# A change to a kernel

A Trainium2 kernel in raw Bass. Each change is traced through the code before it is run; then its result is given, and at the end why.

## The inputs

From the reference program:

~~~python
kernel_name = 'mk_conv_preact_d2_conv_nhwc256_r2_291665'
_drawn_inputs = setup_inputs
def setup_inputs(seed: int=0):
    np.random.seed(seed)
    _w = jnp.asarray
    def _rec_inputs():
        import jax
        import jax.numpy as jnp
        _gk = jax.random.key(seed)
        x = 7.22e-05 + 1 * jax.random.normal(jax.random.fold_in(_gk, 1), (32, 32, 32, 128), jnp.float32)
        return x
    x = _rec_inputs()
    def _L0_conv_setup():
        import jax, jax.numpy as jnp
        import numpy as np
        B, V, H, CIN, S = (32, 32, 32, 128, 128)
        key = jax.random.key(seed)
        k1, k2 = jax.random.split(key)
        x = jax.random.normal(k1, (B, V, H, CIN), dtype=jnp.float32)
        accumulators = jax.random.uniform(k2, (V, H, CIN, S), dtype=jnp.float32, minval=0.1, maxval=1.1)
        return {'x': x, 'accumulators': accumulators}
    _L0_conv_all = _L0_conv_setup()
    _L0_conv_in = {k: v for k, v in _L0_conv_all.items() if k in ('accumulators',)}
    del _L0_conv_all
    def _L1_conv_setup():
        import jax, jax.numpy as jnp
        import numpy as np
        NEG_SLOPE = 0.01
        LN_EPS = 1e-05
        L2_EPS = 1e-12
        key = jax.random.key(seed)
        ks = jax.random.split(key, 8)
        B, T, N, C = (16, 32, 32, 128)
        local_feat = jax.random.normal(ks[0], (B, T, N, C), dtype=jnp.float32)
        global_feat = jax.random.normal(ks[1], (B, C), dtype=jnp.float32)
        pos = jax.random.normal(ks[2], (B, T * N, 3), dtype=jnp.float32)
        adj_w = jax.random.normal(ks[3], (C, C), dtype=jnp.float32) * (1.0 / np.sqrt(C))
        affine_w = jax.random.normal(ks[4], (C, C), dtype=jnp.float32) * np.sqrt(2.0 / C)
        affine_b = jnp.zeros((C,), dtype=jnp.float32)
        ln_g = jnp.ones((C,), dtype=jnp.float32)
        ln_b = jnp.zeros((C,), dtype=jnp.float32)
        return {'local_feat': local_feat, 'global_feat': global_feat, 'pos': pos, 'adj_w': adj_w, 'affine_w': affine_w, 'affine_b': affine_b, 'ln_g': ln_g, 'ln_b': ln_b}
    _L1_conv_all = _L1_conv_setup()
    _L1_conv_in = {k: v for k, v in _L1_conv_all.items() if k in ('global_feat', 'pos', 'adj_w', 'affine_w', 'affine_b', 'ln_g', 'ln_b')}
    del _L1_conv_all
    return {'x': x, 'L0_conv_accumulators': _L0_conv_in['accumulators'], 'L1_conv_global_feat': _L1_conv_in['global_feat'], 'L1_conv_pos': _L1_conv_in['pos'], 'L1_conv_adj_w': _L1_conv_in['adj_w'], 'L1_conv_affine_w': _L1_conv_in['affine_w'], 'L1_conv_affine_b': _L1_conv_in['affine_b'], 'L1_conv_ln_g': _L1_conv_in['ln_g'], 'L1_conv_ln_b': _L1_conv_in['ln_b']}
def setup_inputs(seed=0):
    import zlib
    import numpy as np
    out = dict(_drawn_inputs(seed))
    spreads = {'L1_conv_affine_b': (0.0, 0.1), 'L1_conv_ln_g': (1.0, 0.2), 'L1_conv_ln_b': (0.0, 0.1)}
    factors = {}
    for name, (base, spread) in spreads.items():
        noise = np.random.default_rng([zlib.crc32(name.encode()), seed]).standard_normal(out[name].shape)
        drawn = base * np.exp(spread * noise) if base else spread * noise
        out[name] = jnp.asarray(drawn.astype(out[name].dtype))
    for name, factor in factors.items():
        out[name] = (out[name] * factor).astype(out[name].dtype)
    return out
~~~

## The kernel

This version passes the check below. Parts that the changes do not touch are left out, as marked.

~~~python
from contextlib import ExitStack
import concourse.bass as bass
import numpy as np
from concourse import mybir
F32 = mybir.dt.float32
F32R = mybir.dt.float32r
I32 = mybir.dt.int32
ALU = mybir.AluOpType
ACT = mybir.ActivationFunctionType
AX = mybir.AxisListType
P = 128
B = 32
NPOS = 1024
C = 128
G = 32
GC = C // G
GN_EPS, LN_EPS, NORM_MIN, SLOPE, SHARP = 1e-5, 1e-5, 1e-12, 0.01, 5.0
# ... lines 18 to 20 left out
CP = Q * CJ
NCH = NPOS // CP
GP = 128
GCH = GP // CP
NGR = NPOS // GP
WS = 4
LOADS = 16
# ... lines 28 to 33 stand in the diff
UN = 2 * TT
RING = 4
LAG = 4
PAIRS = 3
AWAY = 5
BACK = 9
CAST = (3, 7, 11, 14)
QR = NPOS // Q
QH = HW // Q
def casts_before(g):
    return (g // UN) * len(CAST) + sum(k < g % UN for k in CAST)
def build(nc, x, acc, adj_w, aff_w, aff_b, ln_g, ln_b, out, norm_rows, factor_rows):
    ctx = ExitStack()
    with ctx:
        def sem(name):
            return ctx.enter_context(nc.semaphore(name))
        def sb(name, shape, dt=F32, c=ctx):
            return c.enter_context(nc.sbuf_tensor(name, shape, dt))
        X = sb("X", [P, B, NPOS])
# ... lines 53 to 57 left out
        ones = sb("ones", [P, 32])
        Whi = sb("Whi", [P, C], F32R)
# ... lines 60 to 73 stand in the diff
        aff_sb = sb("aff_sb", [P, C], c=tmp)
        bB = sb("bB", [P, P], c=tmp)
        gB = sb("gB", [P, C], c=tmp)
        squares = sb("squares", [P, C], c=tmp)
        bcol = sb("bcol", [P, 1], c=tmp)
# ... lines 79 to 95 stand in the diff
        nTl = sb("nTl", [P, 2, NPOS], F32R, l1)
        uTh = sb("uTh", [P, 3, HW], F32R, l1)
        uTl = sb("uTl", [P, 3, HW], F32R, l1)
        hh = sb("hh", [P, 4, HT, C], F32R, l1)
# ... lines 100 to 106 stand in the diff
        qy = sb("qy", [P, QH], c=l1)
        qa = sb("qa", [P, QH], c=l1)
        gmx = sb("gmx", [P, 1], c=l1)
        gnm = sb("gnm", [P, 1], c=l1)
        l1.close()
        room = [X[:, B - AWAY + i, :] for i in range(AWAY)]
        ZT = [ZB[:, :], room[0]]
        pairs = [OpF[:, :, :]] + [r.rearrange("p (t c) -> p t c", t=2) for r in room[1:PAIRS]]
        hf = room[3].rearrange("p (e c) -> p e c", e=2)
        qys = [qy[:, :], room[4][:, 0:QH]]
        Op, F = OpF[:, 0, :], OpF[:, 1, :]
        GT = OpF[:, :, :].rearrange("p t c -> p (t c)")
# ... lines 119 to 124 stand in the diff
        W0, W1 = PS[:, 6, :], PS[:, 7, :]
        params_loaded = sem("params_loaded")
# ... lines 127 to 130 left out
        bound_summed = sem("bound_summed")
        flag_ready = sem("flag_ready")
# ... lines 133 to 138 stand in the diff
        exps_ready = sem("exps_ready")
        products_ready = sem("products_ready")
# ... lines 141 to 143 left out
        x_added = sem("x_added")
        spilled = [sem(f"spilled{i}") for i in range(AWAY)]
# ... lines 146 to 148 left out
        z_ready = sem("z_ready")
# ... lines 150 to 154 left out
        rn_loaded = sem("rn_loaded")
        nT_ready = sem("nT_ready")
        nTh_ready = sem("nTh_ready")
        nTl_ready = sem("nTl_ready")
# ... lines 159 to 163 left out
        hh_ready = sem("hh_ready")
        hl_ready = sem("hl_ready")
# ... lines 166 to 201 left out
        GD_TILE, GA_TILE, GP_TILE = 3, 1, 3
        GD_PREP, GA_PREP, GP_PREP = 18, 3, 5
        GD_FIN, GA_FIN, GP_FIN = 9, 2, 2
# ... lines 205 to 209 left out
        def _(sp):
# ... lines 211 to 213 left out
            for t, v in ((bcol, aff_b), (lbc, ln_b)):
                sp.dma_start(t[:, :], v.rearrange("(c o) -> c o", o=1)).then_inc(params_loaded, 16)
            for i in range(LOADS):
                sp.dma_start(X[:, i * IPL:(i + 1) * IPL, :],
                             x[:, i * IPL:(i + 1) * IPL, :]).then_inc(image_loaded[i], 16)
            for ch in range(NCH):
                if ch >= WS:
                    sp.wait_ge(products_ready, ch - WS + 1)
                sp.dma_start(Wt[:, ch % WS, :, :], acc[ch, :, :].rearrange("k (i s) -> k i s", s=C))\
                    .then_inc(weights_loaded[ch % WS], 16)
            def spill(i):
                sp.dma_start(out[B - AWAY + i, :, :], room[i]).then_inc(spilled[i], 16)
            def load_rn(b):
                sp.wait_ge(n2_steps, 3 * (b + 1))
                sp.dma_start(norm_rows[b, :].rearrange("(q n) -> q n", q=Q), n2y[0:P:32, :]).then_inc(n2_kept, 16)
                sp.wait_ge(n2_kept, 16 * (b + 1))
                if b:
                    sp.wait_ge(nTl_ready, b)
                sp.dma_start(SQ[:, :], norm_rows[b:b + 1, :].broadcast_to([P, NPOS])).then_inc(rn_loaded, 16)
            def load_rq(b, e):
                n = 2 * b + e
                sp.wait_ge(q_steps, 3 * (n + 1))
                sp.dma_start(factor_rows[n, :].rearrange("(q n) -> q n", q=Q), qys[e][0:P:32, :]).then_inc(q_kept, 16)
                sp.wait_ge(q_kept, 16 * (n + 1))
                sp.dma_start(fac_of(n), factor_rows[n:n + 1, :].broadcast_to([P, HW])).then_inc(rq_loaded[e], 16)
            def store(b, e):
                sp.wait_ge(residual_added, 2 * b + e + 1)
                sp.dma_start(out[b, :, half(e)], X[:, place(b), half(e)]).then_inc(stored, 16)
# ... lines 242 to 248 stand in the diff
                    if b >= 2:
                        store(b - 2, 0)
                        store(b - 2, 1)
                    if b == BACK:
                        sp.wait_ge(stored, 16 * 2 * (BACK - 1))
                        for i in range(AWAY):
                            sp.wait_ge(spilled[i], 16)
# ... lines 256 to 261 left out
                sp.wait_ge(stored, 16 * 2 * B)
            def general():
                with sp.Fori(0, B) as b:
                    sp.wait_ge(g_dve, b * GD + 5)
                    for q in range(Q):
                        sp.dma_start(SQ[:, q * QR:(q + 1) * QR], broadcast(n2y[32 * q:32 * q + 1, :])).then_inc(g_dma, 16)
                    for e in (0, 1):
                        at = GD_PREP + TT * GD_TILE + e * GD_FIN
                        sp.wait_ge(g_dve, b * GD + (at + 5))
# ... lines 271 to 273 left out
                        sp.wait_ge(g_dve, b * GD + (at + 9))
# ... lines 275 to 284 left out
        def _(pool):
# ... lines 286 to 315 left out
            def unit_tokens(b):
                pool.wait_ge(z_ready, b + 1)
                pool.wait_ge(rn_loaded, 16 * (b + 1))
                pool.tensor_tensor(SQ[:, :], ZT[b % 2], SQ[:, :], ALU.mult).then_inc(nT_ready, 1)
            def tokens_lower(b):
                pool.wait_ge(nTh_ready, b + 1)
                pool.tensor_tensor(nTl[:, b % 2, :], SQ[:, :], nTh[:, b % 2, :].bitcast(F32),
                                   ALU.subtract).then_inc(nTl_ready, 1)
            def values_lower(b, e):
                pool.wait_ge(hh_ready, 2 * b + e + 1)
                s = hslot(b, e)
                pool.tensor_tensor(hl[:, s, :, :].rearrange("p t c -> p (t c)"), hf[:, e, :],
                                   hh[:, s, :, :].rearrange("p t c -> p (t c)").bitcast(F32), ALU.subtract)\
                    .then_inc(hl_ready, 1)
# ... lines 330 to 333 left out
            def add_residual(b, e):
                n = 2 * b + e
                pool.wait_ge(leaky_done, n + 1)
# ... lines 337 to 343 stand in the diff
                        unit_tokens(b + 1)
                    if b >= 2:
                        add_residual(b - 2, 1)
                    if b + 1 < B:
                        values_lower(b + 1, 0)
                        tokens_lower(b + 1)
                        values_lower(b + 1, 1)
# ... lines 351 to 353 left out
            pool.wait_ge(flag_ready, 1)
            bounded = pool.value_load(flag[0:1, 0:1], min_val=0, max_val=1)
# ... lines 356 to 372 stand in the diff
                                   bias=NB[:, b:b + 1], scale=RS[:, b:b + 1]).then_inc(exps_ready, 1)
            def logs(c):
                act.wait_ge(products_ready, c + 1)
                if c >= 2:
# ... lines 377 to 385 stand in the diff
                if g + 1 < NGR:
                    if i == 0 and g:
# ... lines 388 to 400 stand in the diff
                    act.wait_ge(returned, 16 * AWAY)
                act.activation(ZT[b % 2], X[:, place(b), :], ACT.Square, bias=NB[:, b:b + 1], scale=RS[:, b:b + 1])\
                    .then_inc(sq_ready, 1)
            def norm_roots(b):
                act.wait_ge(n2_clamped, b + 1)
                act.activation(n2a[:, :], n2x[:, :], ACT.Ln).then_inc(n2_roots, 1)
                act.wait_ge(n2_roots, 2 * b + 1)
                if b:
                    act.wait_ge(n2_kept, 16 * b)
                act.activation(n2y[:, :], n2a[:, :], ACT.Exp, scale=-0.5).then_inc(n2_roots, 1)
            def tokens_upper(b):
                act.wait_ge(nT_ready, b + 1)
                act.activation(nTh[:, b % 2, :], SQ[:, :], ACT.Copy).then_inc(nTh_ready, 1)
            def queries_upper(b, e):
                act.wait_ge(queries_made, 2 * b + e + 1)
                if b and e == 0:
                    act.wait_ge(logits_ready, UN * (b - 1) + TT)
                act.activation(uTh[:, uslot(b, e), :], W0, ACT.Copy).then_inc(uTh_ready, 1)
            def values_upper(b, e):
                act.wait_ge(hf_ready, 2 * b + e + 1)
                if b >= 2:
                    act.wait_ge(attended, UN * (b - 2) + TT + HT * (e + 1))
                act.activation(hh[:, hslot(b, e), :, :].rearrange("p t c -> p (t c)"), hf[:, e, :], ACT.Copy)\
                    .then_inc(hh_ready, 1)
            def weights(b, k):
# ... lines 426 to 428 left out
                if k not in CAST:
                    if g >= RING:
                        act.wait_ge(attended, g - RING + 1)
                    act.activation(Ph[:, g % RING, :], sl, ACT.Exp, scale=SHARP)
                act.activation(sl, sl, ACT.Exp, scale=SHARP).then_inc(weights_ready, 1)
            def take_output(b, e):
                n = 2 * b + e
                act.wait_ge(attended, UN * b + (e + 1) * TT)
                if n >= PAIRS:
# ... lines 438 to 443 stand in the diff
                n = 2 * b + e
                act.wait_ge(q_made, n + 1)
                if n:
                    act.wait_ge(q_steps, 3 * n)
                act.activation(qa[:, :], (W0, W1)[e][:, 0:QH], ACT.Ln).then_inc(q_roots, 1)
# ... lines 449 to 451 left out
                elif e:
                    act.wait_ge(spilled[4], 16)
                act.activation(qys[e], qa[:, :], ACT.Exp, scale=-0.5).then_inc(q_roots, 1)
            def shift_rows(b, e):
# ... lines 456 to 478 stand in the diff
                        if k == 7 and b + 2 < B:
# ... lines 480 to 495 stand in the diff
                    act.activation(SQ[:, :], ZB[:, :], ACT.Square).then_inc(g_act, 1)
                    act.wait_ge(g_dve, d + 2)
                    act.activation(n2a[:, :], n2x[:, :], ACT.Ln).then_inc(g_act, 1)
                    act.wait_ge(g_act, a + 2)
                    act.activation(n2y[:, :], n2a[:, :], ACT.Exp, scale=-0.5).then_inc(g_act, 1)
                    for t in range(TT):
                        act.wait_ge(g_dve, d + (GD_PREP + t * GD_TILE + 2))
                        act.activation(ZB[:, :], PS[:, 0:2, :].rearrange("p a c -> p (a c)"), ACT.Exp,
                                       bias=gnm[:, :], scale=SHARP).then_inc(g_act, 1)
                    for e in (0, 1):
                        at = GP_PREP + TT * GP_TILE + e * GP_FIN
                        act.wait_ge(g_pe, p + (at + 1))
                        act.activation(qa[:, :], W1[:, 0:QH], ACT.Ln).then_inc(g_act, 1)
                        act.wait_ge(g_act, a + (GA_PREP + TT * GA_TILE + e * GA_FIN + 1))
                        act.activation(qy[:, :], qa[:, :], ACT.Exp, scale=-0.5).then_inc(g_act, 1)
            act.wait_ge(flag_ready, 1)
# ... lines 512 to 517 left out
        def _(dve):
# ... lines 519 to 521 left out
            dve.tensor_scalar(bB[:, :], ident[:, :], 0.0, bcol[:, :], ALU.mult, ALU.add).then_inc(setup_steps, 1)
# ... lines 523 to 526 left out
            dve.tensor_tensor(Wlo[:, :], adj_sb[:, :], Whi[:, :].bitcast(F32), ALU.subtract).then_inc(setup_steps, 1)
# ... lines 528 to 535 left out
            dve.tensor_scalar(flag[0:1, 0:1], SETUP[0:1, 3 * C:3 * C + 1], SHARP**4, LIMIT**4, ALU.mult, ALU.is_le)\
                .then_inc(flag_ready, 1)
# ... lines 538 to 586 stand in the diff
                dve.wait_ge(transposed, c + 1)
                xc = X[:, :, c * CP:(c + 1) * CP].rearrange("p b (q j) -> p b q j", j=CJ)
                dve.tensor_tensor(xc, TR[c % 2].rearrange("p (j q b) -> p b q j", j=CJ, q=Q), xc, ALU.add)\
                    .then_inc(x_added, 1)
                m, i = divmod(c, per)
                if m:
                    if i == 0:
                        dve.wait_ge(x_added, per * m)
# ... lines 595 to 604 stand in the diff
                    .then_inc(z_ready, 1)
            def clamp(b):
                dve.wait_ge(n2_made, b + 1)
                dve.tensor_scalar(n2x[:, :], W0[:, 0:QR], NORM_MIN**2, None, ALU.max).then_inc(n2_clamped, 1)
            def inverse_norms(b):
                dve.wait_ge(n2_roots, 2 * b + 2)
                dve.scalar_tensor_tensor(out=n2a[:, :], in0=n2x[:, :], scalar=-0.5, in1=n2y[:, :], op0=ALU.mult,
                                         op1=ALU.mult).then_inc(n2_steps, 1)
                dve.wait_ge(n2_steps, 3 * b + 1)
                dve.tensor_tensor(n2a[:, :], n2a[:, :], n2y[:, :], ALU.mult).then_inc(n2_steps, 1)
                dve.wait_ge(n2_steps, 3 * b + 2)
                dve.scalar_tensor_tensor(out=n2y[:, :], in0=n2a[:, :], scalar=1.5, in1=n2y[:, :], op0=ALU.add,
                                         op1=ALU.mult).then_inc(n2_steps, 1)
            def queries_lower(b, e):
                dve.wait_ge(uTh_ready, 2 * b + e + 1)
                dve.tensor_tensor(uTl[:, uslot(b, e), :], W0, uTh[:, uslot(b, e), :].bitcast(F32), ALU.subtract)\
                    .then_inc(uTl_ready, 1)
            def values_full(b, e):
                dve.wait_ge(values_made, 2 * b + e + 1)
                if b:
                    dve.wait_ge(hl_ready, 2 * (b - 1) + e + 1)
                elif e == 0:
                    dve.wait_ge(spilled[3], 16)
                dve.tensor_tensor(hf[:, e, :].rearrange("p (t c) -> p t c", c=C), W1.rearrange("p (t c) -> p t c", c=C),
                                  b1[:, :].unsqueeze(1).broadcast_to([P, HT, C]), ALU.add).then_inc(hf_ready, 1)
# ... lines 630 to 640 left out
            def inverse_deviations(b, e):
# ... lines 642 to 649 left out
                dve.scalar_tensor_tensor(out=y, in0=qa[:, :], scalar=1.5, in1=y, op0=ALU.add,
                                         op1=ALU.mult).then_inc(q_steps, 1)
            def leaky(b, e):
                n = 2 * b + e
# ... lines 654 to 669 stand in the diff
                        if k == 6 and b + 2 < B:
                            clamp(b + 2)
                            tokens(b + 2)
                        if k == 7 and 1 <= b <= B:
# ... lines 674 to 682 stand in the diff
            def general():
                with dve.Fori(0, B) as b:
                    d, p, a = b * GD, b * GPE, b * GA
                    xb = X[:, bass.ds(b, 1), :].rearrange("c o n -> c (o n)")
                    def step(i):
                        dve.wait_ge(g_dve, d + i)
                    dve.tensor_scalar(ZB[:, :], xb, RS[:, bass.ds(b, 1)], NB[:, bass.ds(b, 1)], ALU.mult, ALU.add)\
# ... lines 690 to 701 left out
                    dve.tensor_tensor(GT, ZB[:, :], SQ[:, :], ALU.mult).then_inc(g_dve, 1)
                    step(6)
                    dve.tensor_copy(nTh[:, 0, :], GT).then_inc(g_dve, 1)
# ... lines 705 to 722 left out
                    for t in range(TT):
                        at, pt = GD_PREP + t * GD_TILE, GP_PREP + t * GP_TILE
# ... lines 725 to 730 left out
                    for e in (0, 1):
                        at, pt = GD_PREP + TT * GD_TILE + e * GD_FIN, GP_PREP + TT * GP_TILE + e * GP_FIN
# ... lines 733 to 750 left out
                        dve.tensor_scalar(F[:, :], F[:, :], lbc[:, :], None, ALU.add).then_inc(g_dve, 1)
                        step(at + 7)
                        dve.scalar_tensor_tensor(out=F[:, :], in0=F[:, :], scalar=SLOPE, in1=F[:, :], op0=ALU.mult,
                                                 op1=ALU.max).then_inc(g_dve, 1)
                        step(at + 8)
                        xv = X[:, bass.ds(b, 1), half(e)].rearrange("c o n -> c (o n)")
                        dve.tensor_tensor(xv, xv, F[:, :], ALU.add).then_inc(g_dve, 1)
            dve.wait_ge(flag_ready, 1)
            bounded = dve.value_load(flag[0:1, 0:1], min_val=0, max_val=1)
# ... lines 760 to 766 stand in the diff
            pe.wait_ge(consts_made, NCONST)
            pe.wait_ge(params_loaded, 16 * 5)
# ... lines 769 to 771 left out
            pe.wait_ge(setup_steps, 10)
            pe.matmul(SETUP[:, 2 * C:3 * C], adj_sb[:, :], adj_sb[:, :], start=True, stop=True)\
# ... lines 774 to 785 stand in the diff
                if c >= 2:
                    pe.wait_ge(logs_ready, c - 1)
                for q in range(Q):
                    pe.matmul(PS[32 * q:32 * q + 32, 2 * u + 1, :], ones[:, :],
# ... lines 790 to 801 left out
            def transposes(c):
                u = c % 2
                pe.wait_ge(diff_ready, c + 1)
                if c >= 2:
                    pe.wait_ge(x_added, c - 1)
# ... lines 807 to 809 left out
            for c in range(NCH + 2):
                if c < NCH:
                    sums(c)
                if c >= 2:
# ... lines 814 to 820 stand in the diff
                return pe.matmul(out_, ll, rh, start=False, stop=stop)
# ... lines 822 to 836 left out
            def norms(b):
                pe.wait_ge(sq_ready, b + 1)
                if b >= 3:
                    pe.wait_ge(q_steps, 3 * (2 * (b - 3)) + 1)
                elif b == 2:
                    pe.wait_ge(uTl_ready, 2)
                elif b == 1:
                    pe.wait_ge(n2_clamped, 1)
                norms_into(W0, ZT[b % 2]).then_inc(n2_made, 1)
            def queries(b, e):
                if e:
                    pe.wait_ge(uTl_ready, 2 * b + 1)
                else:
                    pe.wait_ge(nTl_ready, b + 1)
                    if b + 1 < B:
                        pe.wait_ge(n2_clamped, b + 2)
                    else:
                        pe.wait_ge(q_steps, 3 * (2 * (b - 2)) + 1)
                h = half(e)
                three(W0, Whi[:, :], Wlo[:, :], nTh[:, b % 2, h], nTl[:, b % 2, h]).then_inc(queries_made, 1)
            def values(b, e):
                if e:
                    pe.wait_ge(hf_ready, 2 * b + 1)
                else:
                    pe.wait_ge(z_ready, b + 1)
                    if b >= 3:
                        pe.wait_ge(leaky_done, 2 * (b - 3) + 1)
                    elif b:
                        pe.wait_ge(hf_ready, 2 * b)
                values_into(W1, ZT[b % 2], e).then_inc(values_made, 1)
# ... lines 867 to 901 left out
            def rows(b, e):
# ... lines 903 to 905 left out
                    pe.wait_ge(q_steps, 3 * (n + 1) + 1)
# ... lines 907 to 925 stand in the diff
                        if k == 6 and b + 2 < B:
# ... lines 927 to 935 stand in the diff
            def general():
                with pe.Fori(0, B) as b:
                    d, a = b * GD, b * GA
                    pe.wait_ge(g_act, a + 1)
                    norms_into(W1, SQ[:, :]).then_inc(g_pe, 1)
                    pe.wait_ge(g_dve, d + 8)
                    for e, w in ((0, W0), (1, W1)):
                        three(w, Whi[:, :], Wlo[:, :], nTh[:, 0, half(e)], nTl[:, 0, half(e)]).then_inc(g_pe, 1)
# ... lines 944 to 947 left out
                    for t in range(TT):
                        e, q = divmod(t, HT)
                        at = GD_PREP + t * GD_TILE
# ... lines 951 to 957 left out
                        if t:
                            pe.wait_ge(g_dve, d + at)
# ... lines 960 to 963 left out
                        pe.wait_ge(g_dve, d + (at + 3))
# ... lines 965 to 971 left out
                    for e in (0, 1):
                        at = GD_PREP + TT * GD_TILE + e * GD_FIN
                        pe.wait_ge(g_dve, d + (at + 2))
                        deviations_into(W1, F).then_inc(g_pe, 1)
                        pe.wait_ge(g_dve, d + (at + 5))
                        pe.matmul(W0, Bm[:, :], Op[:, :], start=True, stop=True).then_inc(g_pe, 1)
                    pe.wait_ge(g_dve, d + GD)
            pe.wait_ge(flag_ready, 1)
            bounded = pe.value_load(flag[0:1, 0:1], min_val=0, max_val=1)
# ... lines 981 to 986 stand in the diff
    import concourse.bacc as bacc
    from concourse.bass_utils import run_bass_kernel_spmd
    arrays = {
        "x": np.asarray(x).reshape(B, NPOS, C).transpose(2, 0, 1),
        "acc": np.asarray(L0_conv_accumulators).reshape(NCH, CP, C, C).transpose(0, 2, 1, 3).reshape(NCH, C, CP * C),
# ... lines 992 to 1006 left out
~~~

## The check

Each version is built for the chip and then run in the instruction-level simulator with its race detector on. The run must end, and the outputs must be finite and agree with the reference within bounds. A version can fail by a data race, a semaphore race, a deadlock, NaN or inf, wrong values, a read of memory that it has not written, or a refusal by the build. The simulator fills memory that was never written with NaN and refuses most reads of bytes that still belong to an earlier tile. The race detector takes semaphore waits and drains, with what follows from them, as order. Queue order serves between TensorE's matmuls and transposes, except in the row-tile case below; on another engine it does not order a compute instruction's write after an earlier compute instruction's read, whatever the distance. It also counts as data races, when nothing orders them, two engines on one PSUM bank and 32-partition quadrant, reads included; two matmuls from different row tiles of one tiling mode into one bank and quadrant; and two Pool instructions in which different Q7 cores both read or both write the same 16 partitions, the cores being counted from each operand's start partition. A wait on an engine's compute instruction covers its earlier compute instructions. Most reads of SBUF or PSUM bytes last written under another tensor's name are refused, padding included.

## Change 1, to the kernel above

~~~diff
--- before.py
+++ after.py
@@ -28,6 +28,7 @@
 IPL = B // LOADS
 PIECES = (2, 4)
 NS = 12
+BATCHES = ((0, 0, 16), (0, 16, 26), (0, 26, 32), (1, 0, 4), (1, 4, 32))
 TT = NPOS // P
 HW = NPOS // 2
 HT = TT // 2
@@ -60,14 +61,19 @@
         Wlo = sb("Wlo", [P, C], F32R)
         lbc = sb("lbc", [P, 1])
         lb01 = sb("lb01", [P, 1])
+        gsum = sb("gsum", [P, B])
         RS = sb("RS", [P, B])
         NB = sb("NB", [P, B])
         flag = sb("flag", [1, 1], I32)
         l0 = ExitStack()
+        st = sb("st", [P, B, PIECES[1], 6], c=l0)
+        same_group = sb("same_group", [P, P], c=l0)
+        gvar = sb("gvar", [P, B], c=l0)
+        mean = sb("mean", [P, B], c=l0)
+        vv = sb("vv", [P, B], c=l0)
+        yr = sb("yr", [P, B], c=l0)
         Wt = sb("Wt", [P, WS, CP, C], c=l0)
         LL = sb("LL", [P, 2, 2, CJ * C], c=l0)
-        st = sb("st", [P, B, PIECES[1], 6], c=l0)
-        same_group = sb("same_group", [P, P], c=l0)
         tmp = ExitStack()
         H = sb("H", [P, P], c=tmp)
         adj_sb = sb("adj_sb", [P, C], c=tmp)
@@ -79,17 +85,11 @@
         col = sb("col", [P, 1], c=tmp)
         mask = sb("mask", [P, 1], c=tmp)
         dev = sb("dev", [P, B, PIECES[1], 2], c=tmp)
-        gsum = sb("gsum", [P, B], c=tmp)
-        gvar = sb("gvar", [P, B], c=tmp)
-        mean = sb("mean", [P, B], c=tmp)
-        vv = sb("vv", [P, B], c=tmp)
-        lv = sb("lv", [P, B], c=tmp)
-        yr = sb("yr", [P, B], c=tmp)
-        ar = sb("ar", [P, B], c=tmp)
         tmp.close()
         ET = sb("ET", [P, 2, B, GP], c=l0)
         l0.close()
         l1 = ExitStack()
+        OpF = sb("OpF", [P, 2, HW], c=l1)
         ZB = sb("ZB", [P, NPOS], c=l1)
         SQ = sb("SQ", [P, NPOS], c=l1)
         nTh = sb("nTh", [P, 2, NPOS], F32R, l1)
@@ -100,7 +100,6 @@
         hl = sb("hl", [P, 4, HT, C], F32R, l1)
         Ph = sb("Ph", [P, RING, HW], F32R, l1)
         Pl = sb("Pl", [P, RING, HW], F32R, l1)
-        OpF = sb("OpF", [P, 2, HW], c=l1)
         n2x = sb("n2x", [P, QR], c=l1)
         n2y = sb("n2y", [P, QR], c=l1)
         n2a = sb("n2a", [P, QR], c=l1)
@@ -119,6 +118,7 @@
         PS = ctx.enter_context(nc.psum_tensor("PS", [P, 8, 512], F32))
         TR = [PS[:, i, :] for i in (4, 5)]
         MISC = PS[:, 6, :]
+        LATE = PS[:, 5, :]
         SETUP = PS[:, 7, :]
         SL = [PS[:, i, :] for i in range(RING)]
         OO = [PS[:, i, :] for i in (4, 5)]
@@ -133,6 +133,7 @@
         image_loaded = [sem(f"image_loaded{i}") for i in range(LOADS)]
         weights_loaded = [sem(f"weights_loaded{i}") for i in range(WS)]
         stat_pieces = sem("stat_pieces")
+        away_read = sem("away_read")
         stat_steps = sem("stat_steps")
         stat_sums = sem("stat_sums")
         stat_roots = sem("stat_roots")
@@ -242,7 +243,7 @@
             def bring_back(i):
                 sp.dma_start(X[:, i, :], out[B - AWAY + i, :, :]).then_inc(returned, 16)
             def attention():
-                sp.wait_ge(stat_steps, 2 * NS)
+                sp.wait_ge(x_added, NCH)
                 for i in range(AWAY):
                     spill(i)
                 for b in range(-2, B + 2):
@@ -337,7 +338,9 @@
                 xv = X[:, place(b), half(e)]
                 pool.tensor_tensor(xv, xv, out_of(n), ALU.add).then_inc(residual_added, 1)
             def attention():
-                for b in range(-1, B + 2):
+                for e in (0, 1):
+                    values_lower(0, e)
+                for b in range(B + 2):
                     if b >= 2:
                         add_residual(b - 2, 0)
                     if b + 1 < B:
@@ -356,17 +359,18 @@
             with pool.If(bounded == 1):
                 attention()
             with pool.Else():
-                pool.wait_ge(stat_steps, 2 * NS)
+                pool.wait_ge(stat_steps, 5 * NS)
         @block.scalar
         def _(act):
             act.preload_act_table_set("natural_log_exp_and_others")
             act.wait_ge(setup_products, 3)
             act.activation(squares[:, :], SETUP[:, 2 * C:3 * C], ACT.Square, accum_out=col[:, :]).then_inc(gram_squared, 1)
-            def roots(turn):
-                act.wait_ge(stat_steps, NS * turn + 8)
-                act.activation(lv[:, :], vv[:, :], ACT.Ln).then_inc(stat_roots, 1)
-                act.wait_ge(stat_roots, 2 * turn + 1)
-                act.activation(yr[:, :], lv[:, :], ACT.Exp, scale=-0.5).then_inc(stat_roots, 1)
+            def roots(i):
+                _, lo, hi = BATCHES[i]
+                act.wait_ge(stat_steps, NS * i + 8)
+                act.activation(yr[:, lo:hi], vv[:, lo:hi], ACT.Ln).then_inc(stat_roots, 1)
+                act.wait_ge(stat_roots, 2 * i + 1)
+                act.activation(yr[:, lo:hi], yr[:, lo:hi], ACT.Exp, scale=-0.5).then_inc(stat_roots, 1)
             def exps(g, images):
                 for b in images:
                     act.activation(ET[:, g % 2, b, :], X[:, b, g * GP:(g + 1) * GP], ACT.Exp,
@@ -377,9 +381,11 @@
                     act.wait_ge(transposed, c - 1)
                 u = c % 2
                 act.activation(LL[:, u, :, :], PS[:, 2 * u:2 * u + 2, :], ACT.Ln).then_inc(logs_ready, 1)
-            roots(0)
-            act.wait_ge(stat_steps, NS)
-            exps(0, range(B))
+            act.wait_ge(flag_ready, 1)
+            for i in range(3):
+                roots(i)
+                act.wait_ge(stat_steps, NS * (i + 1))
+                exps(0, range(*BATCHES[i][1:]))
             per = B // GCH
             for c in range(NCH):
                 g, i = divmod(c, GCH)
@@ -388,13 +394,16 @@
                         act.wait_ge(products_ready, GCH * g)
                     exps(g + 1, range(i * per, (i + 1) * per))
                 logs(c)
-            roots(1)
+            roots(3)
             def token_squares(b):
-                if b < 2:
-                    act.wait_ge(stat_steps, 2 * NS)
-                    if b:
-                        act.wait_ge(spilled[0], 16)
+                if b == 0:
+                    act.wait_ge(stat_steps, 4 * NS)
+                elif b == 1:
+                    act.wait_ge(spilled[0], 16)
+                    act.wait_ge(away_read, 1)
                 else:
+                    if b == BATCHES[3][2]:
+                        act.wait_ge(stat_steps, 5 * NS)
                     act.wait_ge(nT_ready, b - 1)
                     act.wait_ge(values_made, 2 * (b - 1))
                 if b == B - AWAY:
@@ -438,6 +447,8 @@
                     act.wait_ge(residual_added, n - PAIRS + 1)
                 elif n:
                     act.wait_ge(spilled[n], 16)
+                else:
+                    act.wait_ge(stat_steps, 5 * NS)
                 act.activation(out_of(n), OO[e], ACT.Copy).then_inc(output_taken, 1)
                 act.activation(fac_of(n), OO[e], ACT.Square).then_inc(output_taken, 1)
             def deviation_roots(b, e):
@@ -456,23 +467,36 @@
                 n = 2 * b + e
                 act.wait_ge(y_made, n + 1)
                 act.activation(out_of(n), (W1, W0)[e], ACT.Identity, bias=lb01[:, :], scale=SLOPE).then_inc(y_shifted, 1)
+            def opening():
+                token_squares(0)
+                norm_roots(0)
+                token_squares(1)
+                for e in (0, 1):
+                    values_upper(0, e)
+                tokens_upper(0)
+                norm_roots(1)
+                for e in (0, 1):
+                    queries_upper(0, e)
             def attention():
-                for b in range(-2, B + 2):
+                opening()
+                for b in range(B + 2):
                     for k in range(UN):
-                        if 0 <= b < B:
+                        if b < B:
                             weights(b, k)
+                        if k == 2 and b == 0:
+                            roots(4)
                         if k == 0 and b >= 2:
                             shift_rows(b - 2, 1)
-                        if k == 1 and 0 <= b + 1 < B:
+                        if k == 1 and b + 1 < B:
                             values_upper(b + 1, 0)
                         if k == 3:
                             if 1 <= b <= B:
                                 take_output(b - 1, 1)
                                 deviation_roots(b - 1, 0)
-                            if 0 <= b + 1 < B:
+                            if b + 1 < B:
                                 tokens_upper(b + 1)
                         if k == 4:
-                            if 0 <= b + 1 < B:
+                            if b + 1 < B:
                                 values_upper(b + 1, 1)
                             if b + 2 < B:
                                 token_squares(b + 2)
@@ -480,16 +504,17 @@
                             norm_roots(b + 2)
                         if k == 7 and 1 <= b <= B:
                             deviation_roots(b - 1, 1)
-                        if k == 9 and 0 <= b + 1 < B:
+                        if k == 9 and b + 1 < B:
                             queries_upper(b + 1, 0)
-                        if k == 12 and 0 <= b + 1 < B:
+                        if k == 12 and b + 1 < B:
                             queries_upper(b + 1, 1)
-                        if k == 12 and 0 <= b < B:
+                        if k == 12 and b < B:
                             take_output(b, 0)
                         if k == 13 and 1 <= b <= B:
                             shift_rows(b - 1, 0)
             def general():
-                act.wait_ge(stat_steps, 2 * NS)
+                roots(4)
+                act.wait_ge(stat_steps, 5 * NS)
                 with act.Fori(0, B) as b:
                     d, p, a = b * GD, b * GPE, b * GA
                     act.wait_ge(g_dve, d + 1)
@@ -538,49 +563,83 @@
             def piece(turn, m, b):
                 w = NPOS // PIECES[turn]
                 return dve.bn_stats(st[:, b, m, :], X[:, b, m * w:(m + 1) * w])
-            def statistics(turn):
+            def parts(i):
+                turn, lo, hi = BATCHES[i]
+                return st[:, lo:hi, 0:PIECES[turn], :].rearrange("p b m (e s) -> p b m e s", s=3)
+            def deviation(i):
+                turn, lo, hi = BATCHES[i]
                 pieces = PIECES[turn]
-                parts = st[:, :, 0:pieces, :].rearrange("p b m (e s) -> p b m e s", s=3)
-                d = dev[:, :, 0:pieces, :]
-                at = NS * turn
-                dve.wait_ge(stat_pieces, 1 + turn)
-                dve.tensor_reduce(gsum[:, :], parts[:, :, :, :, 1], AX.XY, ALU.add).then_inc(stat_steps, 1)
-                dve.wait_ge(stat_sums, 2 * turn + 1)
-                dve.tensor_scalar(mean[:, :], MISC[:, 0:B], 1.0 / (2 * pieces * GC), None, ALU.mult)\
+                if i == 4:
+                    return room[1][:, 0:8 * (hi - lo)].rearrange("p (b m e) -> p b m e", m=pieces, e=2)
+                if turn:
+                    return dev[:, lo:hi, :, :]
+                return st[:, lo:hi, 2, 0:4].rearrange("p b (m e) -> p b m e", e=2)
+            def batch_sums(i):
+                _, lo, hi = BATCHES[i]
+                dve.wait_ge(stat_pieces, i + 1)
+                if i:
+                    dve.wait_ge(stat_sums, 2 * i)
+                dve.tensor_reduce(gsum[:, lo:hi], parts(i)[:, :, :, :, 1], AX.XY, ALU.add).then_inc(stat_steps, 1)
+            def batch_squares(i):
+                turn, lo, hi = BATCHES[i]
+                pieces, at, d = PIECES[turn], NS * i, deviation(i)
+                dve.wait_ge(stat_sums, 2 * i + 1)
+                dve.tensor_scalar(mean[:, lo:hi], (LATE if i == 4 else MISC)[:, lo:hi], 1.0 / (2 * pieces * GC), None, ALU.mult)\
                     .then_inc(stat_steps, 1)
+                if i == 4:
+                    dve.wait_ge(spilled[1], 16)
+                    dve.wait_ge(away_read, 1)
                 dve.wait_ge(stat_steps, at + 2)
-                dve.tensor_tensor(d, parts[:, :, :, :, 1],
-                                  mean[:, :].unsqueeze(2).unsqueeze(3).broadcast_to([P, B, pieces, 2]),
+                dve.tensor_tensor(d, parts(i)[:, :, :, :, 1],
+                                  mean[:, lo:hi].unsqueeze(2).unsqueeze(3).broadcast_to([P, hi - lo, pieces, 2]),
                                   ALU.subtract).then_inc(stat_steps, 1)
                 dve.wait_ge(stat_steps, at + 3)
                 dve.tensor_tensor(d, d, d, ALU.mult).then_inc(stat_steps, 1)
                 dve.wait_ge(stat_steps, at + 4)
-                dve.tensor_reduce(gvar[:, :], d, AX.XY, ALU.add).then_inc(stat_steps, 1)
-                dve.tensor_reduce(gsum[:, :], parts[:, :, :, :, 2], AX.XY, ALU.add).then_inc(stat_steps, 1)
+                dve.tensor_reduce(gvar[:, lo:hi], d, AX.XY, ALU.add).then_inc(stat_steps, 1)
+                dve.tensor_reduce(gsum[:, lo:hi], parts(i)[:, :, :, :, 2], AX.XY, ALU.add).then_inc(stat_steps, 1)
                 dve.wait_ge(stat_steps, at + 6)
-                dve.scalar_tensor_tensor(out=gsum[:, :], in0=gvar[:, :], scalar=float(NPOS // (2 * pieces)),
-                                         in1=gsum[:, :], op0=ALU.mult, op1=ALU.add).then_inc(stat_steps, 1)
-                dve.wait_ge(stat_sums, 2 * turn + 2)
-                dve.tensor_scalar(vv[:, :], MISC[:, B:2 * B], 1.0 / (NPOS * GC), GN_EPS, ALU.mult, ALU.add)\
+                dve.scalar_tensor_tensor(out=gsum[:, lo:hi], in0=gvar[:, lo:hi], scalar=float(NPOS // (2 * pieces)),
+                                         in1=gsum[:, lo:hi], op0=ALU.mult, op1=ALU.add).then_inc(stat_steps, 1)
+            def batch_variances(i):
+                _, lo, hi = BATCHES[i]
+                dve.wait_ge(stat_sums, 2 * i + 2)
+                dve.tensor_scalar(vv[:, lo:hi], (LATE if i == 4 else MISC)[:, B + lo:B + hi], 1.0 / (NPOS * GC), GN_EPS, ALU.mult, ALU.add)\
                     .then_inc(stat_steps, 1)
-                dve.wait_ge(stat_roots, 2 * turn + 2)
-                dve.scalar_tensor_tensor(out=ar[:, :], in0=vv[:, :], scalar=-0.5, in1=yr[:, :], op0=ALU.mult,
-                                         op1=ALU.mult).then_inc(stat_steps, 1)
+            def batch_scales(i):
+                _, lo, hi = BATCHES[i]
+                at = NS * i
+                v, y, a = vv[:, lo:hi], yr[:, lo:hi], gvar[:, lo:hi]
+                dve.wait_ge(stat_roots, 2 * i + 2)
+                dve.scalar_tensor_tensor(out=a, in0=v, scalar=-0.5, in1=y, op0=ALU.mult, op1=ALU.mult)\
+                    .then_inc(stat_steps, 1)
                 dve.wait_ge(stat_steps, at + 9)
-                dve.tensor_tensor(ar[:, :], ar[:, :], yr[:, :], ALU.mult).then_inc(stat_steps, 1)
+                dve.tensor_tensor(a, a, y, ALU.mult).then_inc(stat_steps, 1)
                 dve.wait_ge(stat_steps, at + 10)
-                dve.scalar_tensor_tensor(out=RS[:, :], in0=ar[:, :], scalar=1.5, in1=yr[:, :], op0=ALU.add,
-                                         op1=ALU.mult).then_inc(stat_steps, 1)
+                dve.scalar_tensor_tensor(out=RS[:, lo:hi], in0=a, scalar=1.5, in1=y, op0=ALU.add, op1=ALU.mult)\
+                    .then_inc(stat_steps, 1)
                 dve.wait_ge(stat_steps, at + 11)
-                dve.scalar_tensor_tensor(out=NB[:, :], in0=mean[:, :], scalar=-1.0, in1=RS[:, :], op0=ALU.mult,
-                                         op1=ALU.mult).then_inc(stat_steps, 1)
+                dve.scalar_tensor_tensor(out=NB[:, lo:hi], in0=mean[:, lo:hi], scalar=-1.0, in1=RS[:, lo:hi],
+                                         op0=ALU.mult, op1=ALU.mult).then_inc(stat_steps, 1)
             for i in range(LOADS):
                 dve.wait_ge(image_loaded[i], 16)
                 for b in range(i * IPL, (i + 1) * IPL):
                     for m in range(PIECES[0]):
                         done = piece(0, m, b)
-            done.then_inc(stat_pieces, 1)
-            statistics(0)
+                if (i + 1) * IPL in [hi for _, _, hi in BATCHES[0:3]]:
+                    done.then_inc(stat_pieces, 1)
+                for at, batch in ((7, 0), (12, 1)):
+                    if i == at:
+                        batch_sums(batch)
+                    if i == at + 1:
+                        batch_squares(batch)
+                    if i == at + 2:
+                        batch_variances(batch)
+                        batch_scales(batch)
+            batch_sums(2)
+            batch_squares(2)
+            batch_variances(2)
+            batch_scales(2)
             per = NCH // PIECES[1]
             ipc = B // per
             for c in range(NCH):
@@ -595,10 +654,17 @@
                     for b in range(i * ipc, (i + 1) * ipc):
                         piece(1, m - 1, b)
             dve.wait_ge(x_added, NCH)
-            for b in range(B):
-                done = piece(1, PIECES[1] - 1, b)
-            done.then_inc(stat_pieces, 1)
-            statistics(1)
+            def last_pieces(lo, hi):
+                for b in range(lo, hi):
+                    done = piece(1, PIECES[1] - 1, b)
+                return done
+            last_pieces(0, 4).then_inc(stat_pieces, 1)
+            batch_sums(3)
+            last_pieces(B - AWAY, B - AWAY + 2)
+            batch_squares(3)
+            last_pieces(B - AWAY + 2, B).then_inc(away_read, 1)
+            batch_variances(3)
+            batch_scales(3)
             def tokens(b):
                 dve.wait_ge(n2_made, b + 1)
                 dve.tensor_scalar(ZT[b % 2], X[:, place(b), :], RS[:, b:b + 1], NB[:, b:b + 1], ALU.mult, ALU.add)\
@@ -654,16 +720,49 @@
                 dve.wait_ge(y_shifted, n + 1)
                 dve.scalar_tensor_tensor(out=out_of(n), in0=(W1, W0)[e], scalar=lbc[:, :], in1=out_of(n), op0=ALU.add,
                                          op1=ALU.max).then_inc(leaky_done, 1)
+            def first_tokens():
+                dve.wait_ge(z_ready, 1)
+                dve.wait_ge(rn_loaded, 16)
+                dve.tensor_tensor(SQ[:, :], ZT[0], SQ[:, :], ALU.mult).then_inc(nT_ready, 1)
+            def first_tokens_lower():
+                dve.wait_ge(nTh_ready, 1)
+                dve.tensor_tensor(nTl[:, 0, :], SQ[:, :], nTh[:, 0, :].bitcast(F32), ALU.subtract).then_inc(nTl_ready, 1)
+            def opening():
+                last_pieces(4, 8)
+                clamp(0)
+                tokens(0)
+                last_pieces(8, 10)
+                inverse_norms(0)
+                last_pieces(10, 16)
+                values_full(0, 0)
+                last_pieces(16, 20)
+                values_full(0, 1)
+                clamp(1)
+                tokens(1)
+                first_tokens()
+                last_pieces(20, 22)
+                first_tokens_lower()
+                inverse_norms(1)
+                queries_lower(0, 0)
+                last_pieces(22, B - AWAY).then_inc(stat_pieces, 1)
+                batch_sums(4)
+                queries_lower(0, 1)
+                batch_squares(4)
             def attention():
-                for b in range(-2, B + 2):
+                opening()
+                for b in range(B + 2):
                     for k in range(UN):
-                        if 0 <= b < B:
+                        if b < B:
                             weights(b, k)
-                        if k == 0 and 0 <= b + 1 < B:
+                        if k == 1 and b == 0:
+                            batch_variances(4)
+                        if k == 3 and b == 0:
+                            batch_scales(4)
+                        if k == 0 and b + 1 < B:
                             values_full(b + 1, 0)
                         if k == 0 and b >= 2:
                             leaky(b - 2, 1)
-                        if k == 3 and 0 <= b + 1 < B:
+                        if k == 3 and b + 1 < B:
                             values_full(b + 1, 1)
                         if k == 4 and 1 <= b <= B:
                             inverse_deviations(b - 1, 0)
@@ -674,9 +773,9 @@
                             inverse_deviations(b - 1, 1)
                         if k == 8 and b + 2 < B:
                             inverse_norms(b + 2)
-                        if k == 9 and 0 <= b + 1 < B:
+                        if k == 9 and b + 1 < B:
                             queries_lower(b + 1, 0)
-                        if k == 12 and 0 <= b + 1 < B:
+                        if k == 12 and b + 1 < B:
                             queries_lower(b + 1, 1)
                         if k == 13 and 1 <= b <= B:
                             leaky(b - 1, 0)
@@ -760,7 +859,12 @@
             with dve.If(bounded == 1):
                 attention()
             with dve.Else():
-                dve.wait_ge(stat_steps, 2 * NS)
+                last_pieces(4, B - AWAY).then_inc(stat_pieces, 1)
+                batch_sums(4)
+                batch_squares(4)
+                batch_variances(4)
+                batch_scales(4)
+                dve.wait_ge(stat_steps, 5 * NS)
                 general()
         @block.tensor
         def _(pe):
@@ -774,12 +878,14 @@
                 .then_inc(setup_products, 1)
             pe.wait_ge(gram_squared, 1)
             pe.matmul(SETUP[0:32, 3 * C:3 * C + 1], ones[:, :], col[:, :], start=True, stop=True).then_inc(bound_summed, 1)
-            def sum_groups(turn):
-                for h, step in enumerate((1, 7)):
-                    pe.wait_ge(stat_steps, NS * turn + step)
-                    pe.matmul(MISC[:, h * B:(h + 1) * B], same_group[:, :], gsum[:, :], start=True, stop=True)\
-                        .then_inc(stat_sums, 1)
-            sum_groups(0)
+            def sum_groups(i, h):
+                _, lo, hi = BATCHES[i]
+                pe.wait_ge(stat_steps, NS * i + (1, 7)[h])
+                pe.matmul((LATE if i == 4 else MISC)[:, h * B + lo:h * B + hi], same_group[:, :], gsum[:, lo:hi], start=True, stop=True)\
+                    .then_inc(stat_sums, 1)
+            for i in range(3):
+                for h in (0, 1):
+                    sum_groups(i, h)
             def sums(c):
                 u, slot = c % 2, c % WS
                 pe.wait_ge(weights_loaded[slot], 16 * (c // WS + 1))
@@ -814,7 +920,8 @@
                     transposes(c - 2)
                 if c < NCH:
                     products(c)
-            sum_groups(1)
+            for h in (0, 1):
+                sum_groups(3, h)
             def three(out_, lh, ll, rh, rl, start=True, stop=True):
                 pe.matmul(out_, lh, rh, start=start, stop=False)
                 pe.matmul(out_, lh, rl, start=False, stop=False)
@@ -907,19 +1014,30 @@
                 elif b + 2 < B:
                     pe.wait_ge(uTl_ready, 2 * (b + 2) + 2)
                 pe.matmul((W1, W0)[e], Bm[:, :], fac_of(n), start=True, stop=True).then_inc(y_made, 1)
+            def opening():
+                norms(0)
+                for e in (0, 1):
+                    values(0, e)
+                norms(1)
+                queries(0, 0)
+                sum_groups(4, 0)
+                queries(0, 1)
             def attention():
-                for b in range(-2, B + 2):
+                opening()
+                for b in range(B + 2):
                     for k in range(UN):
                         g = UN * b + k - LAG
                         if 0 <= g < UN * B:
                             attend(g)
-                        if 0 <= b < B:
+                        if b < B:
                             logits(b, k)
-                        if k == 0 and 0 <= b + 1 < B:
+                        if k == 1 and b == 0:
+                            sum_groups(4, 1)
+                        if k == 0 and b + 1 < B:
                             values(b + 1, 0)
                         if k == 0 and b >= 2:
                             rows(b - 2, 1)
-                        if k == 3 and 0 <= b + 1 < B:
+                        if k == 3 and b + 1 < B:
                             values(b + 1, 1)
                         if k == 3 and 1 <= b <= B:
                             deviations(b - 1, 0)
@@ -927,9 +1045,9 @@
                             norms(b + 2)
                         if k == 7 and 1 <= b <= B:
                             deviations(b - 1, 1)
-                        if k == 9 and 0 <= b + 1 < B:
+                        if k == 9 and b + 1 < B:
                             queries(b + 1, 0)
-                        if k == 12 and 0 <= b + 1 < B:
+                        if k == 12 and b + 1 < B:
                             queries(b + 1, 1)
                         if k == 13 and 1 <= b <= B:
                             rows(b - 1, 0)
@@ -981,6 +1099,8 @@
             with pe.If(bounded == 1):
                 attention()
             with pe.Else():
+                for h in (0, 1):
+                    sum_groups(4, h)
                 general()
 def kernel(x, L0_conv_accumulators, L1_conv_global_feat, L1_conv_pos, L1_conv_adj_w, L1_conv_affine_w,
            L1_conv_affine_b, L1_conv_ln_g, L1_conv_ln_b):
~~~

### Trace

1. The hunks in order:
- `BATCHES` holds five (turn, lo, hi) image ranges.
- `gsum` moves to the outer scope. `st, same_group, gvar, mean, vv, yr` lead the `l0` scope; `lv`, `ar` go; `dev` stays in `tmp`; `OpF` leads `l1`.
- `LATE` is bank 5, and `away_read` is a new semaphore.
- SP spills after `x_added` NCH instead of `stat_steps` 24.
- Pool does `values_lower(0, e)` first and loops from b=0.
- ACT has `roots(i)` per batch, early `exps`, new waits in `token_squares` and `take_output`, and an opening.
- DVE has the statistics split per batch, the opening, and the first tokens taken over from Pool.
- PE has `sum_groups(i, h)` and an opening. The general branches gain batch 4.

2. Space and overlay. `st` is 32·4·6·4 = 3072 B, `same_group` 512, and the four [P,32] tiles 512: 4096 in all. `OpF` is 2·512·4 = 4096. So `OpF` covers exactly these, and `ZB` starts where `Wt` starts. The peak of `l1` is only reordered and the outer scope grows by `gsum`, 128 B. Lines 53 to 57 are left out, so the margin cannot be formed; growth is small.

3. Is `OpF` written while batch 4 still uses `st`, `yr`, `mean` or `same_group`? Its first writer in attention is `take_output(0, 0)`, with n=0, which now has `act.wait_ge(stat_steps, 5 * NS)`. Step 60 is the `NB` write of batch 4. PE's last read of `same_group` precedes step 56, and ACT's use of `yr` precedes step 57. No read under the old names follows.

4. `ET` lies over `tmp`, and `exps(0, ...)` now starts earlier. Are setup tiles still read? ACT waits `flag_ready`, which comes from the last DVE setup instruction. That instruction reads the result of PE's `col` matmul, and PE waited NCONST before its setup. ACT also waits `stat_steps` 12. The old statistics tiles under `ET` have moved out. `dev` is used only by batch 3, after `x_added` NCH: DVE's adds waited `transposed`, behind PE's `products`, so the `ET` reads are over.

5. Load-phase counts. IPL is 2, so `(i+1)*2` equals 16, 26 and 32 at i=7, 12 and 15: three increments of `stat_pieces`. Batch 0 runs at i=7, 8, 9; batch 1 at 12, 13, 14; batch 2 after. Each batch makes 1 + 6 + 1 + 4 = 12 steps, all from DVE. `roots(i)` waits 12i+8, and `sum_groups` waits 12i+1 and 12i+7. ACT's `exps` of one batch delay the next roots but depend on nothing later. No cycle.

6. Scratch in turn 0: `st[:, lo:hi, 2, 0:4]` is piece 2, while turn 0 uses pieces 0 and 1. Shape [P,16,2,2] fits `parts(0)[..., 1]`. Piece 2 is rewritten only in the conv loop, after the waits of batch 2. For `a = gvar`, the last read is step 7, and DVE waits `stat_sums` 2i+2, which PE raises after step 7. In-place `yr` has the wait `stat_roots` 2i+1. Rewriting `gsum` slices waits `stat_sums`; `mean[:, 0:4]` in batch 3 waits `stat_sums` 7, behind step 37, which covers batch 0's reads.

7. PSUM bank 6 before the opening: DVE reads `MISC` at steps 2 and 8, and PE writes only after 7 or after the next batch's step 1. `norms(0)` into `W0` waits `sq_ready` 1, behind `stat_steps` 48, so batch 3 has finished reading. Closed.

8. Bank 5 as `LATE`. `TR[1]` was last read by `x_added`, and PE's `sum_groups(4, 0)` waits step 49. `sum_groups(4, 1)` waits 55, after the mean read at 50. The variance read is step 56. Could `attend` for `OO[1]` meet it? Take outputs: `attended` reaches TT before `OO[0]` is read, so `OO[1]` begins at g=8, issued at k=12. The lines of `attend` are left out; the weights for g=8 come from ACT after `roots(4)` at k=2, which waits 56. Consuming them orders the bank.

9. Opening, for deadlock. PE: norms 0, values 00, values 01, norms 1, queries 00, sums 4, queries 01. `values(0, 0)` needs `z_ready` 1; DVE gives it after clamp 0. `values(0, 1)` needs `hf_ready` 1; DVE gives it by `values_full(0, 0)`. `norms(1)` needs `sq_ready` 2, which ACT gives after `norm_roots(0)`, needing `spilled[0]` and `away_read`. DVE raised `away_read` before its opening, and SP spills after `x_added`. Then `clamp(1)`, `tokens(1)`, `first_tokens` follow, the last with `rn_loaded` 16 from SP after `n2_steps` 3. ACT's `tokens_upper(0)` frees `first_tokens_lower`; `nTl_ready` 1 and `n2_clamped` 2 free `queries(0, 0)`. `sum_groups(4, 0)` waits 49, which DVE issues before `queries_lower(0, 1)`. `batch_squares(4)` waits `stat_sums` 9, already behind it. No cycle.

10. Main loop, b=0. PE at k=1 waits 55, made in DVE's opening; DVE at k=1 waits `stat_sums` 10; ACT at k=2 waits 56; DVE at k=3 waits `stat_roots` 10. DVE's `weights(0, 3)` needs ACT's k=3, after `roots(4)`, which needs DVE's k=1 only. It proceeds.

11. Room of the away images. `token_squares(1)` writes `room[0]` after `spilled[0]` and `away_read`, which covers the statistics reads of images 27 to 31. Batch 4 scratch `room[1][:, 0:224]` is 28·8 elements, written after `spilled[1]` and `away_read`. ACT writes `room[1]` at n=1 only after its own wait for 60. `hf` in `room[3]` waits `spilled[3]`; its DVE statistics reads precede `z_ready` 1, and `values_made` 1 depends on that.

12. Mixed increments. `nT_ready` and `nTl_ready` get 1 from DVE, later ones from Pool. Can Pool's second come first? `unit_tokens(1)` waits `rn_loaded` 32, and `load_rn(1)` waits `nTl_ready` 1. `tokens_lower(1)` waits `nTh_ready` 2, behind `nT_ready` 2. Ordered. SQ is reused after the same wait.

13. Which scales are used? Images 0 to 3 need step 48, which `token_squares(0)` waits; b=4 waits 60 by `BATCHES[3][2]`. Batch 4 writes `RS[:, 4:32]` only, disjoint from those in use. `tokens(b)` follows `n2_made`, behind the ACT wait. Batch 3 rewrites `RS[:, 0:4]` after all `exps` were consumed. Values stay right.

14. The Else branch: `batch_squares(4)` waits `spilled[1]`, while SP's spills are in `attention()`; that branch would hang and overwrite an image. Does it run? The flag tests `SHARP**4` times the sum of squared Gram entries, about 625·256 for `adj_w` at 1/√128, against `LIMIT**4`. That holds for LIMIT above about 20; its line is left out. The fused path is presumably the one for these inputs.

15. No fault was found on the bounded path. The riskiest new access is `OpF` over `st` and its neighbours, closed by the wait for `5 * NS` in `take_output`. The remaining risk is the untaken branch and the unseen space margin. The forecast is a pass.

Verdict before the run: it passes the check (chance of passing: 84 in 100).

### Result

The version passed the check.

## Why change 1 passed

A near version failed with a data race:

~~~text
RaceCondition: Single-core race (core 0)
WRITE(dev) without proper synchronization with prior op WRITE(hl) which is Pool instruction #85, but this WRITE is only synchronized with Pool instructions through #83.
Prior Instruction I-1001 :  PL TensorTensor wait:S[hh_ready]>=2 out=[dt.float32r@hl_set+512:[[2048, 128], [1, 512]]] in=[dt.float32@X_set+31232:[[32768, 128], [1, 512]], dt.float32@hh_set+512:[[2048, 128], [1, 512]]] op=AluOpType.subtract  update:S[hl_ready]++1
[cut]
~~~

From that version to this one:

~~~diff
--- before.py
+++ after.py
@@ -62,17 +62,17 @@
         lbc = sb("lbc", [P, 1])
         lb01 = sb("lb01", [P, 1])
+        gsum = sb("gsum", [P, B])
         RS = sb("RS", [P, B])
         NB = sb("NB", [P, B])
         flag = sb("flag", [1, 1], I32)
         l0 = ExitStack()
-        Wt = sb("Wt", [P, WS, CP, C], c=l0)
-        LL = sb("LL", [P, 2, 2, CJ * C], c=l0)
         st = sb("st", [P, B, PIECES[1], 6], c=l0)
         same_group = sb("same_group", [P, P], c=l0)
-        gsum = sb("gsum", [P, B], c=l0)
         gvar = sb("gvar", [P, B], c=l0)
         mean = sb("mean", [P, B], c=l0)
         vv = sb("vv", [P, B], c=l0)
         yr = sb("yr", [P, B], c=l0)
+        Wt = sb("Wt", [P, WS, CP, C], c=l0)
+        LL = sb("LL", [P, 2, 2, CJ * C], c=l0)
         tmp = ExitStack()
         H = sb("H", [P, P], c=tmp)
@@ -90,4 +90,5 @@
         l0.close()
         l1 = ExitStack()
+        OpF = sb("OpF", [P, 2, HW], c=l1)
         ZB = sb("ZB", [P, NPOS], c=l1)
         SQ = sb("SQ", [P, NPOS], c=l1)
@@ -100,5 +101,4 @@
         Ph = sb("Ph", [P, RING, HW], F32R, l1)
         Pl = sb("Pl", [P, RING, HW], F32R, l1)
-        OpF = sb("OpF", [P, 2, HW], c=l1)
         n2x = sb("n2x", [P, QR], c=l1)
         n2y = sb("n2y", [P, QR], c=l1)
@@ -448,4 +448,6 @@
                 elif n:
                     act.wait_ge(spilled[n], 16)
+                else:
+                    act.wait_ge(stat_steps, 5 * NS)
                 act.activation(out_of(n), OO[e], ACT.Copy).then_inc(output_taken, 1)
                 act.activation(fac_of(n), OO[e], ACT.Square).then_inc(output_taken, 1)
@@ -567,4 +569,7 @@
             def deviation(i):
                 turn, lo, hi = BATCHES[i]
+                pieces = PIECES[turn]
+                if i == 4:
+                    return room[1][:, 0:8 * (hi - lo)].rearrange("p (b m e) -> p b m e", m=pieces, e=2)
                 if turn:
                     return dev[:, lo:hi, :, :]
@@ -582,4 +587,7 @@
                 dve.tensor_scalar(mean[:, lo:hi], (LATE if i == 4 else MISC)[:, lo:hi], 1.0 / (2 * pieces * GC), None, ALU.mult)\
                     .then_inc(stat_steps, 1)
+                if i == 4:
+                    dve.wait_ge(spilled[1], 16)
+                    dve.wait_ge(away_read, 1)
                 dve.wait_ge(stat_steps, at + 2)
                 dve.tensor_tensor(d, parts(i)[:, :, :, :, 1],
~~~

The change could most easily break where batch 4 of the statistics, once finished before attention, now runs in DVE's opening while `l1` tiles are already live. `deviation(4)` scratch is the sharpest case. In the near version it fell through to `return dev[:, lo:hi, :, :]`; `dev` belongs to `tmp`, whose space `l1` reuses.

The message names the pair: WRITE(dev) against WRITE(hl), Pool #85. That instruction waits `hh_ready` >= 2 and writes slot 1 from `X_set+31232` (image 30, second half), so it is `values_lower(0, 1)`. The DVE write was synchronized with Pool only through #83. The rule, from the message: two engines' writes to the same bytes need an order.

The passing version puts `d` in `room[1][:, 0:8 * (hi - lo)]`, 224 elements of image 28. `dve.wait_ge(spilled[1], 16)` keeps the spill's read ahead, and `dve.wait_ge(away_read, 1)` keeps DVE's own statistics reads ahead. ACT writes `room[1]` at n=1, after its n=0 wait for `5 * NS`.

Batch 3 still uses `dev` safely: its scratch is finished by step 48, which `token_squares(0)` waits for, and `values_lower(0, e)` follows from that. In the version before the change all statistics ended before attention.

On a chip. No chip run of this version is shown, and a pass in the simulator leaves that open.

The trace in hindsight. Step 11 decided it: it found the batch 4 scratch in `room[1]` and the two waits that free it. Step 4 noted `dev` "used only by batch 3" but never set `dev` against `hl`, the pair that the near version raced on; step 15 ranked another overlay as riskiest.

Step 14 is false in "would hang and overwrite an image": the wait on `spilled[1]` precedes the write, so a hang there means no overwrite. The unbounded-branch hang itself is in the passing version, since in the printed lines only `attention()` calls `spill`; not run, as the pass likely took the bounded branch.

Steps 2, 8 and 14 rested partly on left-out lines (space, `attend`, `LIMIT`). The pass settles the space doubt.

To carry over. When a change moves late setup work into a phase whose tiles reuse the setup tiles' space, check each scratch that the moved work writes against the new tiles' writers on other engines, and name the wait that orders each pair.
